# Attention output projection split into two per-token-tile PSUM pieces, with the image pipeline's slot order and semaphore counts reworked

A Trainium2 kernel in raw Bass, reviewed for correctness before it was run.

## The reference

~~~python
import numpy as np
import jax
import jax.numpy as jnp
def _softmax(x, axis=-1):
    return jax.nn.softmax(x, axis=axis)
def _gelu(x):
    return jax.nn.gelu(x, approximate=True)
def _silu(x):
    return jax.nn.silu(x)
def _sigmoid(x):
    return jax.nn.sigmoid(x)
def _layernorm(x, axis=-1, eps=1e-05):
    m = jnp.mean(x, axis=axis, keepdims=True)
    v = jnp.var(x, axis=axis, keepdims=True)
    return (x - m) / jnp.sqrt(v + eps)
def _scatter_add(tgt, idx, src, axis=0):
    return tgt.at[idx].add(src)
def _segment_sum(src, seg, n):
    return jax.ops.segment_sum(src, seg, n)
kernel_name = 'mk_vit_tower_cls_d1_tok_img768_r4_33856c'
def setup_inputs(seed: int=0):
    np.random.seed(seed)
    _w = jnp.asarray
    def _rec_inputs():
        import jax
        import jax.numpy as jnp
        _rk = jax.random.key(seed)
        x = 7.57192e-06 + 1.00007 * jax.random.normal(jax.random.fold_in(_rk, 1), (64, 224, 224, 3), jnp.float32)
        cls_tok = 0.02 * jax.random.normal(jax.random.fold_in(_rk, 5), (1, 1, 192), jnp.float32)
        return (x, cls_tok)
    x, cls_tok = _rec_inputs()
    def _L0_tok_setup():
        import jax, jax.numpy as jnp
        import numpy as np
        IMG = 224
        P = 16
        HP = P // 2
        D = 192
        C_IN = 3
        B = 64
        def _crop_shift_pad(images, oh, ow):
            th = IMG - HP
            tw = IMG - HP
            out = jnp.zeros_like(images)
            return out.at[:, oh:oh + th, ow:ow + tw, :].set(images[:, oh:oh + th, ow:ow + tw, :])
        key = jax.random.key(seed)
        k1, k2 = jax.random.split(key, 2)
        images = jax.random.normal(k1, (B, IMG, IMG, C_IN), dtype=jnp.float32)
        pvs = P * P * C_IN * 5
        W = jax.random.normal(k2, (pvs, D), dtype=jnp.float32) * 0.02
        b = jnp.zeros((D,), dtype=jnp.float32)
        return {'images': images, 'W': W, 'b': b}
    _L0_tok_all = _L0_tok_setup()
    _L0_tok_in = {k: v for k, v in _L0_tok_all.items() if k in ('W', 'b')}
    del _L0_tok_all
    def _L0_attn_setup():
        import jax, jax.numpy as jnp
        import numpy as np
        QUAT = 4
        QMAX = float(2 ** QUAT - 1)
        HEADS = 12
        DIM_HEAD = 64
        def ste_round(x):
            return x + jax.lax.stop_gradient(jnp.round(x) - x)
        def fake_quant(q, s, z):
            zr = ste_round(z)
            return s * (jnp.clip(ste_round(q / s) + zr, 0.0, QMAX) - zr)
        key = jax.random.key(seed)
        k0, k1, k2, k3 = jax.random.split(key, 4)
        B, N, dim = (4, 512, 192)
        inner = HEADS * DIM_HEAD
        x = jax.random.normal(k0, (B, N, dim), jnp.float32)
        ww1 = jax.random.normal(k1, (3 * inner, dim), jnp.float32) * 0.02
        ww2 = jax.random.normal(k2, (dim, inner), jnp.float32) * 0.02
        bb2 = jax.random.normal(k3, (dim,), jnp.float32) * 0.02
        f = jnp.float32
        return {'x': x, 'ww1': ww1, 'ww2': ww2, 'bb2': bb2, 'sx1': f(0.27), 'zx1': f(8.0), 'sw1': f(0.0107), 'zw1': f(8.0), 'sq': f(0.15), 'zq': f(8.0), 'sk': f(0.15), 'zk': f(8.0), 'sa': f(1.0 / 15.0), 'za': f(0.0), 'sv': f(0.15), 'zv': f(8.0), 'sx2': f(0.05), 'zx2': f(8.0), 'sw2': f(0.0107), 'zw2': f(8.0)}
    _L0_attn_all = _L0_attn_setup()
    _L0_attn_in = {k: v for k, v in _L0_attn_all.items() if k in ('ww1', 'ww2', 'bb2', 'sx1', 'zx1', 'sw1', 'zw1', 'sq', 'zq', 'sk', 'zk', 'sa', 'za', 'sv', 'zv', 'sx2', 'zx2', 'sw2', 'zw2')}
    del _L0_attn_all
    def _L0_ffn_setup():
        import jax, jax.numpy as jnp
        import numpy as np
        EPS_NORM = 1e-06
        EPS_Q = 1e-05
        def rmsnorm(x, g):
            return x * jax.lax.rsqrt(jnp.mean(x * x, axis=-1, keepdims=True) + EPS_NORM) * g
        def activation_quant(x):
            scale = 127.0 / jnp.maximum(jnp.max(jnp.abs(x), axis=-1, keepdims=True), EPS_Q)
            return jnp.clip(jnp.round(x * scale), -128, 127) / scale
        def weight_quant(w):
            scale = 1.0 / jnp.maximum(jnp.mean(jnp.abs(w)), EPS_Q)
            return jnp.clip(jnp.round(w * scale), -1, 1) / scale
        def bitlinear(x, w, g):
            x_norm = rmsnorm(x, g)
            x_q = x_norm + jax.lax.stop_gradient(activation_quant(x_norm) - x_norm)
            w_q = w + jax.lax.stop_gradient(weight_quant(w) - w)
            return jnp.einsum('bsd,od->bso', x_q, w_q)
        key = jax.random.key(seed)
        k1, k2, k3 = jax.random.split(key, 3)
        B, S, D, H = (8, 1024, 192, 512)
        x = jax.random.normal(k1, (B, S, D), dtype=jnp.float32)
        w_in = jax.random.normal(k2, (2 * H, D), dtype=jnp.float32) * 0.002
        w_out = jax.random.normal(k3, (D, H), dtype=jnp.float32) * 0.002
        g_in = jnp.ones((D,), dtype=jnp.float32)
        g_out = jnp.ones((H,), dtype=jnp.float32)
        return {'x': x, 'w_in': w_in, 'g_in': g_in, 'w_out': w_out, 'g_out': g_out}
    _L0_ffn_all = _L0_ffn_setup()
    _L0_ffn_in = {k: v for k, v in _L0_ffn_all.items() if k in ('w_in', 'g_in', 'w_out', 'g_out')}
    del _L0_ffn_all
    return {'x': x, 'cls_tok': cls_tok, 'L0_tok_W': _L0_tok_in['W'], 'L0_tok_b': _L0_tok_in['b'], 'L0_attn_ww1': _L0_attn_in['ww1'], 'L0_attn_ww2': _L0_attn_in['ww2'], 'L0_attn_bb2': _L0_attn_in['bb2'], 'L0_attn_sx1': _L0_attn_in['sx1'], 'L0_attn_zx1': _L0_attn_in['zx1'], 'L0_attn_sw1': _L0_attn_in['sw1'], 'L0_attn_zw1': _L0_attn_in['zw1'], 'L0_attn_sq': _L0_attn_in['sq'], 'L0_attn_zq': _L0_attn_in['zq'], 'L0_attn_sk': _L0_attn_in['sk'], 'L0_attn_zk': _L0_attn_in['zk'], 'L0_attn_sa': _L0_attn_in['sa'], 'L0_attn_za': _L0_attn_in['za'], 'L0_attn_sv': _L0_attn_in['sv'], 'L0_attn_zv': _L0_attn_in['zv'], 'L0_attn_sx2': _L0_attn_in['sx2'], 'L0_attn_zx2': _L0_attn_in['zx2'], 'L0_attn_sw2': _L0_attn_in['sw2'], 'L0_attn_zw2': _L0_attn_in['zw2'], 'L0_ffn_w_in': _L0_ffn_in['w_in'], 'L0_ffn_g_in': _L0_ffn_in['g_in'], 'L0_ffn_w_out': _L0_ffn_in['w_out'], 'L0_ffn_g_out': _L0_ffn_in['g_out']}
def reference(x, cls_tok, L0_tok_W, L0_tok_b, L0_attn_ww1, L0_attn_ww2, L0_attn_bb2, L0_attn_sx1, L0_attn_zx1, L0_attn_sw1, L0_attn_zw1, L0_attn_sq, L0_attn_zq, L0_attn_sk, L0_attn_zk, L0_attn_sa, L0_attn_za, L0_attn_sv, L0_attn_zv, L0_attn_sx2, L0_attn_zx2, L0_attn_sw2, L0_attn_zw2, L0_ffn_w_in, L0_ffn_g_in, L0_ffn_w_out, L0_ffn_g_out):
    import jax
    import jax.numpy as jnp
    def _L0_tok_ref(images, W, b):
        import jax, jax.numpy as jnp
        import numpy as np
        IMG = 224
        P = 16
        HP = P // 2
        D = 192
        C_IN = 3
        B = 64
        def _crop_shift_pad(images, oh, ow):
            th = IMG - HP
            tw = IMG - HP
            out = jnp.zeros_like(images)
            return out.at[:, oh:oh + th, ow:ow + tw, :].set(images[:, oh:oh + th, ow:ow + tw, :])
        offsets = [(0, 0), (HP, 0), (0, HP), (HP, HP)]
        concat = jnp.concatenate([images] + [_crop_shift_pad(images, oh, ow) for oh, ow in offsets], axis=-1)
        Bn, _, _, C = concat.shape
        g = IMG // P
        x = concat.reshape(Bn, g, P, g, P, C)
        x = x.transpose(0, 1, 3, 2, 4, 5).reshape(Bn, g * g, P * P * C)
        return x @ W + b
    def _L0_attn_ref(x, ww1, ww2, bb2, sx1, zx1, sw1, zw1, sq, zq, sk, zk, sa, za, sv, zv, sx2, zx2, sw2, zw2):
        import jax, jax.numpy as jnp
        import numpy as np
        QUAT = 4
        QMAX = float(2 ** QUAT - 1)
        HEADS = 12
        DIM_HEAD = 64
        def ste_round(x):
            return x + jax.lax.stop_gradient(jnp.round(x) - x)
        def fake_quant(q, s, z):
            zr = ste_round(z)
            return s * (jnp.clip(ste_round(q / s) + zr, 0.0, QMAX) - zr)
        B, N, dim = x.shape
        scale = DIM_HEAD ** (-0.5)
        qkv = fake_quant(x, sx1, zx1) @ fake_quant(ww1, sw1, zw1).T
        q, k, v = jnp.split(qkv, 3, axis=-1)
        def split_heads(t):
            return t.reshape(B, N, HEADS, DIM_HEAD).transpose(0, 2, 1, 3)
        q, k, v = map(split_heads, (q, k, v))
        dots = jnp.einsum('bhnd,bhmd->bhnm', fake_quant(q, sq, zq), fake_quant(k, sk, zk)) * scale
        a = jax.nn.softmax(dots, axis=-1)
        out = jnp.einsum('bhnm,bhmd->bhnd', fake_quant(a, sa, za), fake_quant(v, sv, zv))
        out = out.transpose(0, 2, 1, 3).reshape(B, N, HEADS * DIM_HEAD)
        return fake_quant(out, sx2, zx2) @ fake_quant(ww2, sw2, zw2).T + bb2
    def _L0_ffn_ref(x, w_in, g_in, w_out, g_out):
        import jax, jax.numpy as jnp
        import numpy as np
        EPS_NORM = 1e-06
        EPS_Q = 1e-05
        def rmsnorm(x, g):
            return x * jax.lax.rsqrt(jnp.mean(x * x, axis=-1, keepdims=True) + EPS_NORM) * g
        def activation_quant(x):
            scale = 127.0 / jnp.maximum(jnp.max(jnp.abs(x), axis=-1, keepdims=True), EPS_Q)
            return jnp.clip(jnp.round(x * scale), -128, 127) / scale
        def weight_quant(w):
            scale = 1.0 / jnp.maximum(jnp.mean(jnp.abs(w)), EPS_Q)
            return jnp.clip(jnp.round(w * scale), -1, 1) / scale
        def bitlinear(x, w, g):
            x_norm = rmsnorm(x, g)
            x_q = x_norm + jax.lax.stop_gradient(activation_quant(x_norm) - x_norm)
            w_q = w + jax.lax.stop_gradient(weight_quant(w) - w)
            return jnp.einsum('bsd,od->bso', x_q, w_q)
        h = bitlinear(x, w_in, g_in)
        up, gate = jnp.split(h, 2, axis=-1)
        y = jax.nn.silu(gate) * up
        return bitlinear(y, w_out, g_out)
    h = _L0_tok_ref(x, L0_tok_W, L0_tok_b)
    h = jnp.concatenate([jnp.broadcast_to(cls_tok, (h.shape[0], 1, h.shape[2])), h], axis=1)
    h = h + _L0_attn_ref(_layernorm(h, axis=-1), L0_attn_ww1, L0_attn_ww2, L0_attn_bb2, L0_attn_sx1, L0_attn_zx1, L0_attn_sw1, L0_attn_zw1, L0_attn_sq, L0_attn_zq, L0_attn_sk, L0_attn_zk, L0_attn_sa, L0_attn_za, L0_attn_sv, L0_attn_zv, L0_attn_sx2, L0_attn_zx2, L0_attn_sw2, L0_attn_zw2)
    h = h + _L0_ffn_ref(_layernorm(h, axis=-1), L0_ffn_w_in, L0_ffn_g_in, L0_ffn_w_out, L0_ffn_g_out)
    return h
_drawn_inputs = setup_inputs
def setup_inputs(seed=0):
    import zlib
    import numpy as np
    out = dict(_drawn_inputs(seed))
    spreads = {'L0_tok_b': (0.0, 0.1), 'L0_ffn_g_in': (1.0, 0.6), 'L0_ffn_g_out': (1.0, 0.6)}
    factors = {'cls_tok': 21.392, 'L0_attn_bb2': 3.611, 'L0_ffn_w_in': 8.0, 'L0_ffn_w_out': 8.0}
    for name, (base, spread) in spreads.items():
        noise = np.random.default_rng([zlib.crc32(name.encode()), seed]).standard_normal(out[name].shape)
        drawn = base * np.exp(spread * noise) if base else spread * noise
        out[name] = jnp.asarray(drawn.astype(out[name].dtype))
    for name, factor in factors.items():
        out[name] = (out[name] * factor).astype(out[name].dtype)
    return out
~~~

## The kernel before

This version passed the check below.

Parts that the change does not touch are left out, as marked.

~~~python
import concourse.bass as bass
from concourse import mybir
from contextlib import ExitStack
def vit_tower_kernel(nc, xt, w_tok, tok_b, cls_tok, w1t, w2t, bb2, quant, w_in_t, g_in, w_out_t, g_out,
                     h_res, x_int, h_att, out):
    fp32, bf16, i16, i32 = mybir.dt.float32, mybir.dt.bfloat16, mybir.dt.int16, mybir.dt.int32
    ALU = mybir.AluOpType
    ACT = mybir.ActivationFunctionType
    AX = mybir.AxisListType
    B, N, D = out.shape
    HEADS, DH = 12, 64
    INNER = HEADS * DH
    KH = D // 2
    TOK = [(0, 128), (128, N - 128)]
    R1 = N - 128
    GRID = 14
    KC = 6
    HB = B // 2
    HID = g_out.shape[0]
    PACK = 6
    LN_EPS, RMS_EPS, Q_EPS = 1e-5, 1e-6, 1e-5
    SX1, ZX1, SW1, ZW1, SQ, ZQ, SK, ZK, SA, ZA, SV, ZV, SX2, ZX2, SW2, ZW2 = range(16)
    ctx = ExitStack()
    with ctx:
        def sb(name, shape, dt):
            return ctx.enter_context(nc.sbuf_tensor(name, shape, dt))
        def sem(name):
            return ctx.enter_context(nc.semaphore(name))
# ... lines 29 to 36 left out
        psum = ctx.enter_context(nc.psum_tensor("psum", [128, 8, 512], fp32))
# ... lines 38 to 48 left out
        F_Q, F_K, F_V, F_EXP, F_O, F_Y = range(6)
# ... lines 50 to 93 left out
        s_quant = sem("quant_loaded")
        s_apart = {e: sem(f"waited_{n}") for n, e in enumerate(
            (nc.sync.engine, nc.vector.engine, nc.gpsimd.engine))}
        s_wraw = sem("wraw_loaded")
# ... lines 98 to 146 left out
        INSIDE, TOP, BOTTOM, LEFT, RIGHT = 4, 1, 7, 3, 5
        CORNERS = [(0, 2), (6, 8)]
        P_IN = GRID - 2
        N_PACKS = P_IN + 5
        LAST = P_IN + 4
        STORES = 16 * (2 * PACK * (N_PACKS - 1) + 2 * 5)
        CONST_STEPS = 19
        MIXED = (1, 4)
        def weight_of(cls, chunk):
            quadrants = [(2 * chunk + half) // 3 for half in range(2)]
            hy, hxs = quadrants[0] // 2, [q % 2 for q in quadrants]
            row, col = cls // 3, cls % 3
            by_row = int((row == 0 and hy == 0) or (row == 2 and hy == 1))
            if col == 2 and chunk in MIXED:
                return wmix[:, MIXED.index(chunk), by_row, :]
            by_col = int((col == 0 and 0 in hxs) or (col == 2 and 1 in hxs))
            return weff[:, 2 * by_row + by_col, chunk, :]
        def folds():
            for c in range(KC):
                halves = [(2 * c + half) // 3 for half in range(2)]
                parts = [(0, 128)] if c not in MIXED else [(0, 64), (64, 128)]
                for (p0, p1), quadrant in zip(parts, halves):
                    hy, hx = quadrant // 2, quadrant % 2
                    by_none, by_col, by_row = [wraw[p0:p1, c, 1 + y + 2 * x, :]
                                               for y, x in ((hy, hx), (hy, 1 - hx), (1 - hy, hx))]
                    w = [weff[p0:p1, k, c, :] for k in range(4)]
                    mix = [wmix[p0:p1, MIXED.index(c), k, :] for k in range(2)] if c in MIXED else None
                    if c in MIXED and hx == 1:
                        both, col = mix[1], mix[0]
                        same = [(w[3], w[2]), (w[1], w[0])]
                    else:
                        both, col = w[3], w[1]
                        same = [(mix[1], w[2]), (mix[0], w[0])] if mix else []
                    yield both, wraw[p0:p1, c, 0, :], by_none
                    yield w[2], both, by_col
                    yield col, both, by_row
                    for dst, src in same:
                        yield dst, src, None
        FOLDS = len(list(folds()))
        def pack_rows(s, last):
            return B if last and s == 2 else 128
        SLOTS = [[("o", 1, -1), ("xt", 0, 1)],
                 [("qk", 0, 1), ("qk", 1, 1), ("qk", 2, 1)],
                 [("o", 2, -1), ("qk", 3, 1)],
                 [("qk", 4, 1), ("qk", 5, 1), ("v", 0, 1)],
                 [("o", 0, 0), ("y", 0, -1)],
                 [("v", 1, 1), ("v", 2, 1), ("v", 3, 1)]]
        PIECES = [p for slot in SLOTS for p in slot]
        PER = {"xt": 1, "qk": 6, "v": 4, "o": 3, "y": 1}
        NP = len(PIECES)
        def exists(b, d):
            return not isinstance(b, int) or 0 <= b + d < B
        def nth(kind, k, image):
            return PER[kind] * image + k + 1
        def bank_of(par, n):
            return 6 + (NP * par + n) % 2
        def before(b, n):
            back, m = 0, n - 2
            while back < 3:
                if m < 0:
                    back, m = back + 1, m + NP
                bb = b - back
                kind, k, d = PIECES[m]
                if exists(bb, d) and not (isinstance(bb, int) and bb < -1):
                    return kind, nth(kind, k, bb + d)
                m -= 2
            return None
        ORD = [0, 2, 1, 3]
# ... lines 215 to 217 left out
        NT = B * N // 128
        RT = B * N - NT * 128
        NPAIR = NT // 2 + 1
        LAGS = 6
# ... lines 222 to 264 left out
        def over_images(eng, step):
# ... lines 266 to 270 left out
            for b in range(B - 3, B + 1):
                step(b, b % 2)
        def dst_rows(dram, y, x, half, along_x):
            t0 = 1 + y * GRID + x
            img = dram[half * HB:(half + 1) * HB, :, :]
# ... lines 276 to 279 left out
        def _(sp):
            sp.dma_start(wraw[:, :, :, :], w_tok).then_inc(s_wraw, 16)
            sp.dma_start(sc[:, :], quant.partition_broadcast(128)).then_inc(s_quant, 16)
            for dst, src in ((tokb, tok_b), (bb2b, bb2), (ginb, g_in), (goutb, g_out)):
                sp.dma_start(dst[:, :], src.partition_broadcast(128)).then_inc(s_bias, 16)
            sp.dma_start(clsb[:, :], cls_tok.partition_broadcast(B)).then_inc(s_bias, 16)
            def load_pack(i, last=False):
                for s in range(2 if last else PACK):
                    wait_apart(sp, s_emb, PACK * i + s - PACK + 1)
                    sp.dma_start(xring[:, s, :], xt[bass.ds(PACK * i + s, 1), :, :]
                                 .rearrange("a p n -> p (a n)")).then_inc(s_x[s], 16)
            load_pack(0)
            with sp.Fori(1, P_IN) as i:
                load_pack(i)
            weights = [w1t, w2t, w_in_t, w_out_t]
            for n, i in enumerate(range(P_IN, LAST)):
                load_pack(i)
                wait_apart(sp, s_stage_free, n)
                if n == 0:
                    sp.wait_ge(s_weffe, FOLDS)
                    sp.wait_ge(s_weff0, 4)
                w = weights[n]
                sp.dma_start(stage[0:w.shape[0], 0:w.shape[1]], w).then_inc(s_stage_in, 16)
            load_pack(LAST, last=True)
            sp.wait_ge(s_st1, STORES)
            def load_xq(image, par):
                for t, (t0, r) in enumerate(TOK):
                    sp.dma_start(xq[0:r, par, t, :], x_int[bass.ds(image, 1), t0:t0 + r, :]
                                 .rearrange("a n d -> (a n) d")).then_inc(s_xq[par], 16)
            def image_step(b, par):
                nxt = 1 - par
                if exists(b, 2):
                    wait_apart(sp, full["xt"], b + 1)
                    load_xq(b + 2, par)
                if exists(b, 1):
                    wait_apart(sp, s_h2, b)
                    for t, (t0, r) in enumerate(TOK):
                        sp.dma_start(hin[0:r, nxt, t, :], h_res[bass.ds(b + 1, 1), t0:t0 + r, :]
                                     .rearrange("a n d -> (a n) d")).then_inc(s_hin[nxt], 16)
                if exists(b, -1) and not (isinstance(b, int) and b < 0):
                    wait_apart(sp, s_h2, b)
                    for t, (t0, r) in enumerate(TOK):
                        sp.dma_start(h_att_img[bass.ds(b - 1, 1), t0:t0 + r, :]
                                     .rearrange("a n d -> (a n) d"), h2[0:r, nxt, t, :])\
                          .then_inc(s_h2st[nxt], 16)
            load_xq(0, 0)
            over_images(sp, image_step)
            for p in range(2):
                sp.wait_ge(s_h2st[p], 32 * (B // 2))
            def pair_step(t, par):
                if at := pair_of(t)(0):
                    r, n = at
                    wait_apart(sp, s_t["zc"], t - 1)
                    sp.dma_start(tin[0:r, par, 0:n, :], pair_rows(h_att, t, r, n)).then_inc(s_t3[par], 16)
            over_pairs(sp, pair_step)
            for p in range(2):
                sp.wait_ge(s_t3o[p], loads_of(NPAIR - 1 - (NPAIR - 1 - p) % 2, p))
        @block.scalar
        def _(act):
            def store(i, y, x, half, s, along_x):
                for src, dram in ((hp, h_res), (xb, x_int)):
                    act.dma_start(dst_rows(dram, y, x, half, along_x),
                                  src[:, s, :]).then_inc(s_st1, 16)
            def store_pack(i, y, x, along_x):
                act.wait_ge(s_xb, i + 1)
                act.wait_ge(s_hp, i + 1)
                for s in range(PACK):
                    g, half = s // 2, s % 2
                    if along_x:
                        store(i, y, x + 4 * g, half, s, True)
                    else:
                        store(i, y + 4 * g, x, half, s, False)
# ... lines 352 to 360 left out
            for src, dram in ((hp, h_res), (xb, x_int)):
                for c, (y, x) in enumerate(corners):
                    p0 = (c % 2) * B
                    act.dma_start(dram[:, 1 + y * GRID + x, :], src[p0:p0 + B, c // 2, :]).then_inc(s_st1, 16)
                act.dma_start(dram[:, 0, :], src[0:B, 2, :]).then_inc(s_st1, 16)
            def read_piece(b, par, n):
                kind, k, d = PIECES[n]
                if not exists(b, d) or (isinstance(b, int) and b + d < 0):
                    return
                im, bank = b + d, bank_of(par, n)
                act.wait_ge(full[kind], nth(kind, k, im))
                if kind == "xt":
                    wait(act, full["v"], 4 * im)
                    src = psum[0:KH, bank, :].bitcast(bf16)[:, 0:2 * (N + 1)]\
                        .rearrange("p (c n) -> p c n", c=2)[:, :, 0:N]
                    act.activation(xT[:, :, :], src, ACT.Copy).then_inc(evac[kind], 1)
                elif kind == "qk":
                    if k in (0, 3):
                        wait(act, s_qkb, 2 * im - 1 + k // 3)
                    act.activation(qki[:, 2 * k:2 * k + 2, :], psum[:, bank, 0:2 * N]
                                   .rearrange("p (c n) -> p c n", c=2), ACT.Copy,
                                   scale=fac[:, F_Q:F_Q + 1] if k < 3 else fac[:, F_K:F_K + 1])\
                       .then_inc(evac[kind], 1)
                elif kind == "v":
                    t, half = k // 2, k % 2
                    r, W = TOK[t][1], INNER // 2
                    if k == 0:
                        wait(act, s_vb, im)
                    act.activation(vi[0:r, t, half * W:(half + 1) * W], psum[0:r, bank, 0:W], ACT.Copy,
                                   scale=fac[0:r, F_V:F_V + 1]).then_inc(evac[kind], 1)
                elif kind == "y":
                    wait(act, s_h2, im)
                    act.activation(att[:, 0, :], psum[:, bank, 0:D], ACT.Copy, scale=fac[:, F_Y:F_Y + 1])
                    act.activation(att[0:R1, 1, :], psum[0:R1, bank, D:2 * D], ACT.Copy,
                                   scale=fac[0:R1, F_Y:F_Y + 1]).then_inc(evac[kind], 1)
                else:
                    if k == 0:
                        wait(act, s_ob, im)
                    act.activation(oi[:, 2 * k:2 * k + 2, :], psum[:, bank, 0:2 * N]
                                   .rearrange("p (c n) -> p c n", c=2), ACT.Copy,
                                   scale=fac[:, F_O:F_O + 1]).then_inc(evac[kind], 1)
            act.wait_ge(s_step, CONST_STEPS)
            def image_step(b, par):
                n = 0
                for u in range(U1):
                    U = U1 * b + u
                    if exists(b, 0):
                        r = TOK[u % 2][1]
                        act.wait_ge(s_scores, U + 1)
                        wait(act, s_pi, U - 1)
                        act.activation(ex[0:r, u % 2, :, :].rearrange("p (a h) n -> p a h n", a=2),
                                       psum[0:r, 2 * (u % 2):2 * (u % 2) + 2, 0:2 * N]
                                       .rearrange("p a (h n) -> p a h n", h=2), ACT.Exp,
                                       scale=fac[0:r, F_EXP:F_EXP + 1]).then_inc(s_exp, 1)
                    if exists(b, 0) and u >= 2 or exists(b, -1) and u < 2 and not (isinstance(b, int) and b < 0):
                        G = (3 * b + u // 2 - 1)
                        gp = (par + u // 2 + 1) % 2
                        t0, r = TOK[u % 2]
                        w = 128 if u % 2 == 0 else R1 + 1
                        act.wait_ge(s_pt, U - 1)
                        wait(act, full["o"], G - 1)
                        src = psum[:, 4 + u % 2, :].bitcast(bf16)[:, 0:8 * w]\
                            .rearrange("p (h c q) -> p h c q", h=4, c=2)[:, :, :, 0:r]
                        act.activation(pT[:, gp, :, :, t0:t0 + r], src, ACT.Copy).then_inc(s_ptr, 1)
                    for _ in SLOTS[u]:
                        read_piece(b, par, n)
                        n += 1
            over_images(act, image_step)
            def pair_step(t, par):
# ... lines 430 to 442 left out
                if at := pair(2):
                    r, n = at
                    for a in range(n):
                        act.wait_ge(s_t["hid"], 2 * (t - 2) + a + 1)
                        wait(act, s_t["y"], 2 * (t - 3) + a + 1)
                        act.activation(silu[0:r, a, :], psum[0:r, 2 * a + 1, :], ACT.Silu,
                                       scale=pt[0:r, 0, par, F_, a:a + 1]).then_inc(s_t["silu"], 1)
                if at := pair(3):
                    r, n = at
# ... lines 452 to 495 left out
        def _(pool):
            nc.gpsimd.memset(ident[:, :], 0.0).then_inc(s_stepp, 1)
            nc.gpsimd.memset(ones[:, :], 1.0).then_inc(s_stepp, 1)
            nc.gpsimd.memset(neg_half[:, :], -0.5).then_inc(s_stepp, 1)
            nc.gpsimd.memset(pb[:, :, :, :], 0.0).then_inc(s_stepp, 1)
            nc.gpsimd.memset(vi[:, :, :], 0.0).then_inc(s_stepp, 1)
            pool.wait_ge(s_stepp, 5)
            nc.gpsimd.affine_select(out=ident[:, :], in_=ident[:, :], compare_op=ALU.not_equal, fill=1.0,
                                    base=0, pattern=[[-1, 128]], channel_multiplier=1).then_inc(s_stepp, 1)
            pool.wait_ge(s_wraw, 16)
            for count, (dst, one, two) in enumerate(folds()):
                if two is None:
                    pool.wait_ge(s_weff0, 4)
                    nc.gpsimd.tensor_copy(dst, one).then_inc(s_weffe, 1)
                else:
                    nc.gpsimd.tensor_tensor(dst, one, two, ALU.add).then_inc(s_weffe, 1)
                pool.wait_ge(s_weffe, count + 1)
            pool.wait_ge(s_bias, 80)
            pool.wait_ge(s_step, CONST_STEPS)
            def pack_factors(i, k, s0, s1, r):
                wait_apart(pool, s_mv, k + 1)
                nc.gpsimd.tensor_scalar(ve[0:r, s0:s1], mv[0:r, s0:s1, 1], LN_EPS, None, ALU.add)\
                    .then_inc(s_ve, 1)
                wait_apart(pool, s_ve, k + 1)
                nc.gpsimd.tensor_tensor(rstd[0:r, s0:s1], ve[0:r, s0:s1], neg_half[0:r, s0:s1], ALU.pow)\
                    .then_inc(s_rstd, 1)
                wait_apart(pool, s_rstd, k + 1)
                nc.gpsimd.tensor_scalar(rs[0:r, s0:s1], rstd[0:r, s0:s1], inv[0:r, SX1:SX1 + 1], None, ALU.mult)\
                    .then_inc(s_rs, 1)
                nc.gpsimd.tensor_tensor(hp[0:r, s0:s1, :], hb[0:r, s0:s1, :],
                                        bb2b[0:r, :].unsqueeze(1).to_broadcast([r, s1 - s0, D]), ALU.add)\
                    .then_inc(s_hp, 1)
            def store_done(i):
                wait_apart(pool, s_st1, 16 * 2 * PACK * i)
            pack_factors(0, 0, 0, PACK, 128)
            with pool.Fori(1, P_IN + 4) as i:
                store_done(i)
                pack_factors(i, i, 0, PACK, 128)
            store_done(LAST)
            for s in range(3):
                pack_factors(LAST, LAST + s, s, s + 1, pack_rows(s, True))
            def hin_count(image, par):
                return 32 * ((image - par) // 2 + 1) if isinstance(image, int) else 16 * (image - par) + 32
            def h2_count(image, par):
                return 32 * ((image - par) // 2) if isinstance(image, int) else 16 * (image - par)
            def image_step(b, par):
                if exists(b, -1):
                    nxt = 1 - par
                    wait_apart(pool, s_hin[nxt], hin_count(b - 1, nxt))
                    if not isinstance(b, int) or b > 2:
                        wait_apart(pool, s_h2st[nxt], h2_count(b - 1, nxt))
                    pool.wait_ge(evac["y"], b)
                    nc.gpsimd.tensor_tensor(h2[:, nxt, 0, :], hin[:, nxt, 0, :], att[:, 0, :], ALU.add)
                    nc.gpsimd.tensor_tensor(h2[0:R1, nxt, 1, :], hin[0:R1, nxt, 1, :], att[0:R1, 1, :], ALU.add)\
                        .then_inc(s_h2, 1)
            over_images(pool, image_step)
            def pair_step(t, par):
                pair, oth, g = pair_of(t), 1 - par, nc.gpsimd
                if at := pair(3):
                    r, n = at
                    wait_apart(pool, s_t["square"], t - 2)
                    wait_apart(pool, s_t["y_factors"], t - 4)
                    g.tensor_scalar(val(1, oth, MS, r, n), val(1, oth, T_, r, n), 1.0 / HID, RMS_EPS,
                                    ALU.mult, ALU.add).then_inc(s_t["yms"], 1)
                    pool.wait_ge(s_t["yms"], t - 2)
                    g.tensor_tensor(val(1, oth, RMS, r, n), val(1, oth, MS, r, n), neg_half[0:r, 0:n], ALU.pow)\
                        .then_inc(s_t["y_rms"], 1)
                if at := pair(0):
                    r, n = at
                    wait_apart(pool, s_t["mean_var"], t + 1)
                    wait_apart(pool, s_t["x_factors"], t - 1)
                    g.tensor_scalar(val(0, par, MS, r, n), mv3[0:r, par, 0:n, 1], 1.0 + RMS_EPS,
                                    LN_EPS * RMS_EPS, ALU.mult, ALU.add).then_inc(s_t["vareps"], 1)
                    pool.wait_ge(s_t["vareps"], t + 1)
                    g.tensor_tensor(val(0, par, RMS, r, n), val(0, par, MS, r, n), neg_half[0:r, 0:n], ALU.pow)\
                        .then_inc(s_t["x_rms"], 1)
                if at := pair(2):
                    r, n = at
                    for a in range(n):
                        pool.wait_ge(s_t["y"], 2 * (t - 2) + a + 1)
                        if a == 0:
                            wait(pool, s_t["yi"], t - 3)
                        g.tensor_tensor(yg[0:r, par, a, :], yy[0:r, a, :], goutb[0:r, :], ALU.mult)\
                            .then_inc(s_t["yg"], 1)
            over_pairs(pool, pair_step)
        @block.vector
        def _(dve):
            v = nc.vector
            dve.wait_ge(s_wraw, 16)
            for k in range(1, 5):
                v.tensor_tensor(weff[:, 0, :, :], wraw[:, :, 0, :] if k == 1 else weff[:, 0, :, :],
                                wraw[:, :, k, :], ALU.add).then_inc(s_weff0, 1)
                dve.wait_ge(s_weff0, k)
            dve.wait_ge(s_quant, 16)
# ... lines 590 to 620 left out
            def slot_stats(k, s, r, cls_row=False):
                if cls_row:
                    v.tensor_copy(hb[0:r, s, :], clsb[0:r, :]).then_inc(s_h, 1)
                else:
                    dve.wait_ge(s_emb, k + 1)
                    v.tensor_tensor(hb[0:r, s, :], psum[0:r, s, 0:D], tokb[0:r, :], ALU.add).then_inc(s_h, 1)
                dve.wait_ge(s_h, k + 1)
                v.bn_stats(st[0:r, s, :], hb[0:r, s, :]).then_inc(s_st, 1)
# ... lines 629 to 648 left out
            with dve.Fori(1, P_IN) as i:
                pack_step(i)
            def quantise_weight(n, rows, cols, dst, scale, low, high):
                v.tensor_scalar(stage_i[0:rows, 0:cols], stage[0:rows, 0:cols], scale, None, ALU.mult)\
                    .then_inc(s_stage_free, 1)
# ... lines 654 to 687 left out
            def image_step(b, par):
                nxt = 1 - par
                for u in range(U1):
                    U = U1 * b + u
                    p, r = u % 2, TOK[u % 2][1]
                    if exists(b, 0):
                        dve.wait_ge(s_exp, U + 1)
                        v.tensor_reduce(zsum[0:r, p, :], ex[0:r, p, :, :], AX.X, ALU.add).then_inc(s_zsum, 1)
                    if exists(b, 0 if u else -1):
                        rb = TOK[1 - p][1]
                        dve.wait_ge(s_pi, U)
                        wait(dve, s_pt, U - 3)
                        clip(pb[0:rb, (u - 1) % 3, :, 0:N], pi[0:rb, 1 - p, :, 0:N], None, rb, ZA)\
                            .then_inc(s_pb, 1)
                    if exists(b, 0):
                        dve.wait_ge(s_zsum, U + 1)
                        v.reciprocal(zinv[0:r, p, :], zsum[0:r, p, :]).then_inc(s_zinv, 1)
                    if u == 0 and exists(b, 0):
                        dve.wait_ge(evac["v"], 4 * (b + 1))
                        wait(dve, full["o"], 3 * (b - 1))
                        clip(vb[:, par, :, :], vi[:, :, :], None, 128, ZV).then_inc(s_vb, 1)
                    if u == 3 and exists(b, -1) and not (isinstance(b, int) and b < 0):
                        dve.wait_ge(evac["o"], 3 * b)
                        wait(dve, full["y"], b - 1)
                        clip(ob[:, :, 0:N], oi[:, :, :], None, 128, ZX2).then_inc(s_ob, 1)
                    if u in (2, 4) and exists(b, 1):
                        half = 0 if u == 2 else 1
                        dve.wait_ge(evac["qk"], 6 * (b + 1) + 3 * (half + 1))
                        wait(dve, s_scores, 6 * b)
                        clip(qkb[:, nxt, 6 * half:6 * half + 6, 0:N], qki[:, 6 * half:6 * half + 6, :], None,
                             128, (ZQ, ZK)[half]).then_inc(s_qkb, 1)
                    if exists(b, 0):
                        dve.wait_ge(s_zinv, U + 1)
                        v.scalar_tensor_tensor(pi[0:r, p, :, 0:N], ex[0:r, p, :, :], inv[0:r, SA:SA + 1],
                                               zinv[0:r, p, :].unsqueeze(2).to_broadcast([r, 4, N]),
                                               ALU.mult, ALU.mult).then_inc(s_pi, 1)
            over_images(dve, image_step)
            def factors(which, x, t, j, par, r, n):
                step, done = s_t[x + "_step"], s_t[x + "_factors"]
                V = lambda k: val(which, par, k, r, n)
                dve.wait_ge(s_t[x + "_rms"], j + 1)
                wait(dve, s_t[x + "_amax"] if which else s_t["amax"], j + 1)
                v.tensor_tensor(V(T_), V(RMS), V(MAX), ALU.mult).then_inc(step, 1)
                dve.wait_ge(step, 3 * j + 1)
                v.tensor_scalar(V(A127), V(T_), Q_EPS, 1.0 / 127.0, ALU.max, ALU.mult).then_inc(step, 1)
# ... lines 733 to 808 left out
        def _(pe):
# ... lines 810 to 833 left out
            for s, pair in enumerate(CORNERS):
                pe.wait_ge(s_x[s], 16 * N_PACKS)
                pe.wait_ge(s_h, PACK * (LAST - 1) + s + 1)
                for side, cls in enumerate(pair):
                    last = tile(s, cls, side * B, B)
                last.then_inc(s_emb, 1)
            pe.wait_ge(s_h, PACK * LAST + 3)
            pe.wait_ge(s_wq, 4)
            def product(b, par, n):
# ... lines 843 to 847 left out
                if prior := before(b, n):
                    wait(pe, evac[prior[0]], prior[1])
                if kind == "xt":
                    pe.wait_ge(s_xq[ip], xq_count(im, ip))
                    dst = psum[0:KH, bank, :].bitcast(bf16)[:, 0:2 * (N + 1)]\
                        .rearrange("p (c n) -> p c n", c=2)
                    for c in range(2):
                        for t, (t0, r) in enumerate(TOK):
                            last = nc.tensor.transpose(dst[:, c, t0:t0 + r],
                                                       xq[0:r, ip, t, c * KH:(c + 1) * KH], ident[0:r, 0:r])
                elif kind == "qk":
                    if k == 0:
                        pe.wait_ge(evac["xt"], im + 1)
                    for j in range(2):
                        ch = (2 * k + j) * 128
                        for c in range(2):
                            last = mm(psum[:, bank, j * N:(j + 1) * N], w1b[:, c, ch:ch + 128], xT[:, c, :],
                                      start=(c == 0), stop=(c == 1))
                elif kind == "v":
                    t, half = k // 2, k % 2
                    t0, r = TOK[t]
                    W = INNER // 2
                    for c in range(2):
                        last = mm(psum[0:r, bank, 0:W], xT[:, c, t0:t0 + r],
                                  w1b[:, c, 2 * INNER + half * W:2 * INNER + (half + 1) * W],
                                  start=(c == 0), stop=(c == 1))
                elif kind == "o":
                    G = 3 * im + k
                    gp = (ip + k) % 2
                    pe.wait_ge(s_ptr, 2 * G + 2)
                    pe.wait_ge(s_vb, im + 1)
                    for i in range(4):
                        head, j, po = 4 * k + i, ORD.index(i), (i % 2) * DH
                        dst = psum[po:po + DH, bank, (i // 2) * N:(i // 2 + 1) * N]
                        mm(dst, vb[:, ip, 0, head * DH:(head + 1) * DH], pT[:, gp, j, 0, 0:N],
                           start=True, stop=False)
                        last = mm(dst, vb[0:R1, ip, 1, head * DH:(head + 1) * DH], pT[0:R1, gp, j, 1, 0:N],
                                  start=False, stop=True)
                else:
                    pe.wait_ge(s_ob, im + 1)
                    for t, (t0, r) in enumerate(TOK):
                        for c in range(6):
                            last = mm(psum[0:r, bank, t * D:(t + 1) * D], ob[:, c, t0:t0 + r], w2b[:, c, :],
                                      start=(c == 0), stop=(c == 5))
                last.then_inc(full[kind], 1)
            def xq_count(image, par):
                return 32 * ((image - par) // 2 + 1) if isinstance(image, int) else 16 * (image - par) + 32
            def image_step(b, par):
                n = 0
                for u in range(U1):
                    U = U1 * b + u
                    if exists(b, 0) and u >= 2 or exists(b, -1) and u < 2 and not (isinstance(b, int) and b < 0):
                        r = TOK[u % 2][1]
                        w = 128 if u % 2 == 0 else R1 + 1
                        pe.wait_ge(s_pb, U - 1)
                        wait(pe, s_ptr, U - 3)
                        dst = psum[:, 4 + u % 2, :].bitcast(bf16)[:, 0:8 * w]\
                            .rearrange("p (h c q) -> p h c q", h=4, c=2)
                        for j in range(4):
                            for c in range(2):
                                last = nc.tensor.transpose(dst[:, j, c, 0:r],
                                                           pb[0:r, (u - 2) % 3, j, c * 128:(c + 1) * 128],
                                                           ident[0:r, 0:r])
                        last.then_inc(s_pt, 1)
                    if exists(b, 1 if u == 5 else 0):
                        w, ip = (u + 1) % U1, par if u < 5 else 1 - par
                        t0, r = TOK[w % 2]
                        if u == 5:
                            pe.wait_ge(s_qkb, 2 * b + 4)
                        wait(pe, s_exp, U)
                        for i in range(4):
                            head, po = 4 * (w // 2) + i, (i % 2) * DH
                            c = head // 2
                            last = mm(psum[0:r, 2 * (w % 2) + i % 2, (i // 2) * N:(i // 2 + 1) * N],
                                      qkb[po:po + DH, ip, c, t0:t0 + r], qkb[po:po + DH, ip, 6 + c, 0:N],
                                      start=True, stop=True)
                        last.then_inc(s_scores, 1)
                    for _ in SLOTS[u]:
                        product(b, par, n)
                        n += 1
            over_images(pe, image_step)
            pe.wait_ge(evac["y"], B)
            def pair_step(t, par):
                pair = pair_of(t)
                if at := pair(2):
                    r, n = at
                    pe.wait_ge(s_t["xb"], t - 1)
                    wait(pe, s_t["xT_read"], t - 2)
                    dst = psum[0:KH, 4, :].bitcast(bf16)[:, 0:512].rearrange("p (a c n) -> p a c n", a=2, c=2)
                    for a in range(n):
                        for c in range(2):
                            last = nc.tensor.transpose(dst[:, a, c, 0:r], zb3[0:r, a, c * KH:(c + 1) * KH],
                                                       ident[0:r, 0:r])
                    last.then_inc(s_t["xT_summed"], 1)
                if at := pair(4):
                    r, n = at
                    pe.wait_ge(s_t["yb"], t - 3)
                    wait(pe, s_t["yT_read"], t - 4)
                    dst = psum[:, 5, :].bitcast(bf16).rearrange("p (a c n) -> p a c n", a=2, c=4)
                    for a in range(n):
                        for c in range(4):
                            last = nc.tensor.transpose(dst[:, a, c, 0:r], yb3[0:r, a, c * 128:(c + 1) * 128],
                                                       ident[0:r, 0:r])
                    last.then_inc(s_t["yT_summed"], 1)
                if at := pair(2):
                    r, n = at
                    pe.wait_ge(s_t["xT_read"], t - 1)
                    for a in range(n):
                        wait(pe, s_t["y"], 2 * (t - 3) + a + 1)
                        for half in (1, 0):
                            for c in range(2):
                                last = mm(psum[0:r, 2 * a + half, :], zT3[:, a, c, 0:r],
                                          winb[:, c, half * HID:(half + 1) * HID],
                                          start=(c == 0), stop=(c == 1))
                        last.then_inc(s_t["hid"], 1)
                if at := pair(4):
                    r, n = at
                    pe.wait_ge(s_t["yT_read"], t - 3)
                    wait(pe, s_t["o_ready"], t - 4)
                    for a in range(n):
                        for c in range(4):
                            last = mm(psum[0:r, 6, a * D:(a + 1) * D], yT3[:, a, c, 0:r], woutb[:, c, :],
                                      start=(c == 0), stop=(c == 3))
                    last.then_inc(s_t["o_summed"], 1)
            over_pairs(pe, pair_step)
def kernel(**inputs):
# ... lines 974 to 977 left out
    B, IMG, _, C = x.shape
    P, G = 16, 14
    D = inputs["L0_tok_W"].shape[1]
# ... lines 981 to 1005 left out
    aps = [nc.dram_tensor(k, a.shape, mybir.dt.from_np(a.dtype), kind="ExternalInput").ap()
           for k, a in arrays.items()]
    N = G * G + 1
    h_res = nc.dram_tensor("h_res", (B, N, D), mybir.dt.float32, kind="Internal").ap()
    x_int = nc.dram_tensor("x_int", (B, N, D), mybir.dt.bfloat16, kind="Internal").ap()
    h_att = nc.dram_tensor("h_att", (B, N, D), mybir.dt.float32, kind="Internal").ap()
    out = nc.dram_tensor("out", (B, N, D), mybir.dt.float32, kind="ExternalOutput").ap()
# ... lines 1013 to 1016 left out
~~~

## The change

The output projection of an image used to be one piece that filled both token tiles into one PSUM bank. It becomes two pieces, y0 and y1, each with its own bank turn, evacuation and residual add, so that the residual add for the first tile can start earlier and the banks turn over more evenly. The Q, K and V products are spread again over the six slots: v0 moves forward to slot 1, qk2 to slot 2, and qk3 to qk5 fill slot 3. The Vector engine quantises Q at u = 3 instead of u = 2, and every count on `full["y"]`, `evac["y"]` and `s_h2` is doubled.

~~~diff
--- before.py
+++ after.py
@@ -185,15 +185,15 @@
         FOLDS = len(list(folds()))
         def pack_rows(s, last):
             return B if last and s == 2 else 128
         SLOTS = [[("o", 1, -1), ("xt", 0, 1)],
-                 [("qk", 0, 1), ("qk", 1, 1), ("qk", 2, 1)],
-                 [("o", 2, -1), ("qk", 3, 1)],
-                 [("qk", 4, 1), ("qk", 5, 1), ("v", 0, 1)],
+                 [("qk", 0, 1), ("qk", 1, 1), ("v", 0, 1)],
+                 [("o", 2, -1), ("qk", 2, 1)],
+                 [("qk", 3, 1), ("qk", 4, 1), ("qk", 5, 1)],
                  [("o", 0, 0), ("y", 0, -1)],
-                 [("v", 1, 1), ("v", 2, 1), ("v", 3, 1)]]
+                 [("y", 1, -1), ("v", 1, 1), ("v", 2, 1), ("v", 3, 1)]]
         PIECES = [p for slot in SLOTS for p in slot]
-        PER = {"xt": 1, "qk": 6, "v": 4, "o": 3, "y": 1}
+        PER = {"xt": 1, "qk": 6, "v": 4, "o": 3, "y": 2}
         NP = len(PIECES)
         def exists(b, d):
             return not isinstance(b, int) or 0 <= b + d < B
         def nth(kind, k, image):
@@ -311,14 +311,14 @@
                 if exists(b, 2):
                     wait_apart(sp, full["xt"], b + 1)
                     load_xq(b + 2, par)
                 if exists(b, 1):
-                    wait_apart(sp, s_h2, b)
+                    wait_apart(sp, s_h2, 2 * b)
                     for t, (t0, r) in enumerate(TOK):
                         sp.dma_start(hin[0:r, nxt, t, :], h_res[bass.ds(b + 1, 1), t0:t0 + r, :]
                                      .rearrange("a n d -> (a n) d")).then_inc(s_hin[nxt], 16)
                 if exists(b, -1) and not (isinstance(b, int) and b < 0):
-                    wait_apart(sp, s_h2, b)
+                    wait_apart(sp, s_h2, 2 * b)
                     for t, (t0, r) in enumerate(TOK):
                         sp.dma_start(h_att_img[bass.ds(b - 1, 1), t0:t0 + r, :]
                                      .rearrange("a n d -> (a n) d"), h2[0:r, nxt, t, :])\
                           .then_inc(s_h2st[nxt], 16)
@@ -388,12 +388,12 @@
                         wait(act, s_vb, im)
                     act.activation(vi[0:r, t, half * W:(half + 1) * W], psum[0:r, bank, 0:W], ACT.Copy,
                                    scale=fac[0:r, F_V:F_V + 1]).then_inc(evac[kind], 1)
                 elif kind == "y":
-                    wait(act, s_h2, im)
-                    act.activation(att[:, 0, :], psum[:, bank, 0:D], ACT.Copy, scale=fac[:, F_Y:F_Y + 1])
-                    act.activation(att[0:R1, 1, :], psum[0:R1, bank, D:2 * D], ACT.Copy,
-                                   scale=fac[0:R1, F_Y:F_Y + 1]).then_inc(evac[kind], 1)
+                    r = TOK[k][1]
+                    wait(act, s_h2, 2 * im - 1 + k)
+                    act.activation(att[0:r, k, :], psum[0:r, bank, 0:D], ACT.Copy,
+                                   scale=fac[0:r, F_Y:F_Y + 1]).then_inc(evac[kind], 1)
                 else:
                     if k == 0:
                         wait(act, s_ob, im)
                     act.activation(oi[:, 2 * k:2 * k + 2, :], psum[:, bank, 0:2 * N]
@@ -543,12 +543,12 @@
                     nxt = 1 - par
                     wait_apart(pool, s_hin[nxt], hin_count(b - 1, nxt))
                     if not isinstance(b, int) or b > 2:
                         wait_apart(pool, s_h2st[nxt], h2_count(b - 1, nxt))
-                    pool.wait_ge(evac["y"], b)
-                    nc.gpsimd.tensor_tensor(h2[:, nxt, 0, :], hin[:, nxt, 0, :], att[:, 0, :], ALU.add)
-                    nc.gpsimd.tensor_tensor(h2[0:R1, nxt, 1, :], hin[0:R1, nxt, 1, :], att[0:R1, 1, :], ALU.add)\
-                        .then_inc(s_h2, 1)
+                    for t, (_, r) in enumerate(TOK):
+                        pool.wait_ge(evac["y"], 2 * b - 1 + t)
+                        nc.gpsimd.tensor_tensor(h2[0:r, nxt, t, :], hin[0:r, nxt, t, :], att[0:r, t, :], ALU.add)\
+                            .then_inc(s_h2, 1)
             over_images(pool, image_step)
             def pair_step(t, par):
                 pair, oth, g = pair_of(t), 1 - par, nc.gpsimd
                 if at := pair(3):
@@ -707,12 +707,12 @@
                         wait(dve, full["o"], 3 * (b - 1))
                         clip(vb[:, par, :, :], vi[:, :, :], None, 128, ZV).then_inc(s_vb, 1)
                     if u == 3 and exists(b, -1) and not (isinstance(b, int) and b < 0):
                         dve.wait_ge(evac["o"], 3 * b)
-                        wait(dve, full["y"], b - 1)
+                        wait(dve, full["y"], 2 * b - 2)
                         clip(ob[:, :, 0:N], oi[:, :, :], None, 128, ZX2).then_inc(s_ob, 1)
-                    if u in (2, 4) and exists(b, 1):
-                        half = 0 if u == 2 else 1
+                    if u in (3, 4) and exists(b, 1):
+                        half = 0 if u == 3 else 1
                         dve.wait_ge(evac["qk"], 6 * (b + 1) + 3 * (half + 1))
                         wait(dve, s_scores, 6 * b)
                         clip(qkb[:, nxt, 6 * half:6 * half + 6, 0:N], qki[:, 6 * half:6 * half + 6, :], None,
                              128, (ZQ, ZK)[half]).then_inc(s_qkb, 1)
@@ -884,12 +884,12 @@
                         last = mm(dst, vb[0:R1, ip, 1, head * DH:(head + 1) * DH], pT[0:R1, gp, j, 1, 0:N],
                                   start=False, stop=True)
                 else:
                     pe.wait_ge(s_ob, im + 1)
-                    for t, (t0, r) in enumerate(TOK):
-                        for c in range(6):
-                            last = mm(psum[0:r, bank, t * D:(t + 1) * D], ob[:, c, t0:t0 + r], w2b[:, c, :],
-                                      start=(c == 0), stop=(c == 5))
+                    t0, r = TOK[k]
+                    for c in range(6):
+                        last = mm(psum[0:r, bank, 0:D], ob[:, c, t0:t0 + r], w2b[:, c, :],
+                                  start=(c == 0), stop=(c == 5))
                 last.then_inc(full[kind], 1)
             def xq_count(image, par):
                 return 32 * ((image - par) // 2 + 1) if isinstance(image, int) else 16 * (image - par) + 32
             def image_step(b, par):
@@ -925,9 +925,9 @@
                     for _ in SLOTS[u]:
                         product(b, par, n)
                         n += 1
             over_images(pe, image_step)
-            pe.wait_ge(evac["y"], B)
+            pe.wait_ge(evac["y"], 2 * B)
             def pair_step(t, par):
                 pair = pair_of(t)
                 if at := pair(2):
                     r, n = at
~~~

## The check

The check is the build for the chip, then a run in the instruction-level simulator with its race detector on. The run must end, and the outputs must be finite and agree with the reference within bounds. The ways it can end:

A. it passes
B. a data race: two accesses to the same memory (SBUF, PSUM or DRAM) that nothing orders, a PSUM bank conflict among them
C. a semaphore race: a wait that different increments can meet, or an increment or clear that is not ordered with a wait and can change what the wait sees
D. deadlock or hang: instructions wait on each other for ever, whether the build finds the cycle, the simulator stops, or the run times out
E. NaN or inf turns up in an output or on the way
F. wrong values: finite, but they differ from the reference by more than the check allows
G. a read of memory that was never written or still holds another tile's data, or an access out of bounds
H. the build refuses the kernel: no space, an operand or instruction that the hardware rules do not allow, or a check of the builder such as low-precision accumulation
I. the chip stops the program with an error

## The review, before the run

**PSUM banks 6 and 7.** `NP` goes from 15 to 16, so `bank_of` no longer alternates with image parity: even n uses bank 6 and odd n bank 7. `before` steps back by 2 and wraps by `NP`, so it stays on the same parity.

The order is now o1, xt, qk0, qk1, v0, o2, qk2, qk3, qk4, qk5, o0, y0, y1, v1, v2, v3. The steady-state priors are:
- y0 (n=11) waits for qk5.
- y1 (n=12) waits for o0.
- v1 waits for y0, and v2 waits for y1.
- The next image's o1 waits for v2, and its xt for v3.

Edge steps checked:
- b=-1: v2 skips y1 and o0 and finds qk4.
- b=0: qk0 skips the missing o1 and finds v2 of image 0; v2 finds o0.
- b=B-1: o2 wraps to v3 of image B-1; y0 finds o2.
- b=B: o1 finds y1 of image B-2, o2 finds y0 of image B-2, y0 finds o2, y1 finds o1.

Within each kind, pieces still appear in ascending k per image, so `nth` matches increment order. PE and ACT both advance n for every piece, existing or not, so they agree on the bank.

**y counts.** PE and ACT each increment twice per image.
- Pool waits `2 * b - 1 + t` for image b-1: 2(b-1)+1, then 2(b-1)+2. Correct.
- ACT overwrites `att[0:r, k, :]` after `s_h2` reaches `2 * im - 1 + k`, which is pool's add k of image im-1. Correct; it is -1 at im=0, like the existing `s_qkb` wait.
- SP's `2 * b` covers both adds of image b-1 before `hin` is refilled and `h2` stored.
- DVE's `2 * b - 2` covers both y products of image b-2 before `ob` is rewritten.
- PE's final `2 * B` follows the last y1, so banks are free for the pair phase.

Each of these semaphores is raised by one in-order engine.

**xT.** ACT rewrites it after `full["v"]` reaches 4·im. v3 is still the last reader in PE order, and qk0's `evac["xt"]` wait still precedes v0.

**vi.** v0 now lands in slot 1 and waits `s_vb >= b+1`, raised by DVE at u=0 of the same step. That DVE work needs the exp at u=0 and, from step b-1, v pieces and PE's `s_pt` and `full["o"]` counts. There is no cycle.

**qki and qkb.** The Q clip at u=3 waits for 6(b+1)+3, met by qk2 in ACT slot 2. The K clip at u=4 waits for 6(b+1)+6, met by qk5 in slot 3. ACT's waits before qk0 (2b+1) and qk3 (2b+2) are met by step b-1's clips. PE at u=5 needs 2b+4, raised by DVE at u=4.

**Deadlock.** DVE at 6b+3 needs ACT's slot 2 and the exp that opens ACT iteration 6b+3. ACT's o0 and PE's y0 in slot 4 need only that DVE iteration's `ob` clip. ACT's y1 needs pool's previous image. SP may prefetch slightly later because y1 sits in slot 5, but xq for image b+2 is still requested a full image ahead. Every dependency points to earlier work.

**Accumulation and shapes.** Each y piece is one group of six matmuls, start at c=0, stop at c=5, into `psum[0:r, bank, 0:D]`; ACT reads the same region, with r=128 or 69. The Trainium skill's PSUM page says a group's first matmul clears the written bits of its bank and quadrants; no second group is open in that bank. Dtypes and arithmetic are unchanged.

**Least trusted.** The elided helpers and pair-phase code: a count there still tied to one y increment per image would be released early. The final PE wait was updated, and the visible SP, ACT, pool and DVE users all agree.

Chances: A 89%, B 3%, C 1%, D 3%, E 0.5%, F 1.5%, G 1%, H 0.9%, I 0.1%.

Forecast: A.

## The result

The version passed the check.

## Which parts matter

Each of these was run through the same check:

- the change without its part at lines 320 to 395 (from `wait_apart(sp, s_h2, b)`) of the kernel before: failed with a data race ("RaceCondition: Single-core race (core 0) / WRITE(att) without proper synchronization with prior op READ(att) which is Pool instruction #120, but this WRITE is only synchronized with Pool instructions through #119. / Prior Instruction I-1796 :  PL TensorTensor wait:S[y_read]>=1 out=[dt.float32@h2_set:[[768, 128], [1, 192]]] in=[dt.float32@hin_set:[[768, 128], [1, 192]], dt.float32@att_set:[[384, 128], [1, 192]]] op=AluOpType.add  update:S[h2_ready]++1")
- the change without its part at lines 547 to 550 (from `pool.wait_ge(evac["y"], b)`) of the kernel before: read memory that it had not written, or went out of bounds ("RuntimeError: Attempt to read data for sbuf tensor att (id: 58) accessed memory that's uninitialized")
- the change without its part at lines 888 to 929 (from `for t, (t0, r) in enumerate(TOK):`) of the kernel before: passed the check

## Why

**The `att` handshake.** This is what the change rebuilt, and the runs decide it. `evac["y"]` now rises twice per image on ACT, and `s_h2` rises twice per image on Pool.
- Pool waits `2 * b - 1 + t` before the add for tile t of image b-1. For b=1 that is 1, then 2.
- ACT waits `wait(act, s_h2, 2 * im - 1 + k)` before it overwrites `att[0:r, k, :]`. That is add k of image im-1.

*Old SP wait before the `h2` store and old ACT part put back: failed.* Each of the two y pieces then evacuates both tiles behind `wait(act, s_h2, im)`. The tool names a Pool add that waits `S[y_read]>=1`. With `2 * b - 1 + t` equal to 1, this is b=1, t=0: the first add of image 0.
- y0 of image 1 would wait for `s_h2` to reach 1, which this add raises.
- So the unordered write should be ACT's second evacuation for image 0, whose wait value is 0. The tool does not name the write's trip.
- In the full version y1 writes only `att[0:r, 1, :]`, so it cannot touch what that add reads.

*Old Pool part put back: failed.* `pool.wait_ge(evac["y"], b)` with b=1 is met by y0 alone, while Pool's second add already reads `att[0:R1, 1, :]`. The simulator reported uninitialised `att`.

**Banks 6 and 7.** `NP` is now 16, so even n uses bank 6 and odd n bank 7. `before` steps by 2 and wraps by `NP`, so it names the previous piece of that bank. y0 (n=11) waits for qk5, y1 (n=12) for o0, v1 for y0, and v2 for y1. A prior older than that piece could let PE write under ACT's read (not run).

**The moved pieces.**
- v0 in slot 1 still waits `wait(act, s_vb, im)` before it overwrites `vi`. That clip is raised at DVE's u=0 of the same step.
- The Q clip at `u == 3` finds qk2 in slot 2. The K clip at `u == 4` finds qk5 in slot 3. PE's `2 * b + 4` at u=5 follows both.

**`hin`, `h2` and `ob`.** SP's `2 * b` covers both adds of image b-1. DVE's `2 * b - 2` covers both products of image b-2 before `ob` is rewritten. Halving the DVE count alone was not run.

**What the check does not see.** The third run put back PE's old product and its final `pe.wait_ge(evac["y"], B)`, and it passed. Read from the code:
- Each piece then computes both tiles into its bank, tile 1 at columns D to 2D.
- ACT's y1 reads `psum[0:r, bank, 0:D]`, so tokens 128 to 196 receive the product of tokens 0 to 68.

A likely reason this passes lies in the reference. q and k have a spread near 0.28, so the scaled dots spread near 0.08 and softmax over 197 tokens is about 0.005. With `sa` = 1/15 and `za` = 0 a probability must reach about 1/30 to round above zero. Attention then quantises to zero, and the projection is zero for every token apart from `bb2`, which `hp` already carries. This is an estimate; no run printed the values.

So the pass does not prove that the split product serves the right tile. That rests on `t0, r = TOK[k]`, matched by `att[0:r, k, :]` on ACT.

The same run shows that `2 * B` is not needed to pass. The pair phase is probably ordered already: SP loads `h_att` only after all `s_h2st` stores, and PE waits for `s_t["xb"]`. Part of that chain is left out above.

## On a chip

The PSUM page of the Trainium skill counts collisions by bank and quadrant rather than by address, so on a chip banks 6 and 7 depend on the `before` and `full` waits holding under real timing. The run with PE's part put back passed although the code then feeds the second tile the wrong product, so a chip run on these inputs would also need another value test of the projection.

## The review in hindsight

The forecast was right. The deciding step was the y count: pool's "2(b-1)+1, then 2(b-1)+2" against ACT's "pool's add k of image im-1". Two of the runs with a part left out put back old code on one side of this handshake and fail, one as a race on `att` and one as an uninitialised read of it. The bank walk, with its edge steps, also holds when recounted.

There is one real gap. The review disposed of wrong values with "Dtypes and arithmetic are unchanged" and gave F 1.5%, without asking whether this check could see the projection at all. The reference lets it be estimated beforehand: near-uniform softmax over 197 tokens, rounded with step 1/15, should give zeros. Low odds on F were still correct, but probably in part for a reason the review did not give.

It also named, correctly, the updated final PE wait under the least trusted place. The run with that wait back at `B` passed, so the check does not depend on that update. The remark that ACT's o0 and PE's y0 "need only that DVE iteration's `ob` clip" is loose: o0 also needs `s_ptr`, and y0 also needs the evacuation of qk5. Neither changes the verdict.

## What to carry to other kernels

When one piece of a pipeline becomes two, recount both sides of its handshake: the consumer's wait must cover the half it reads, and the producer's wait must cover the reader of the half it overwrites. Leaving either side old failed here, one as a race and the other as an uninitialised read. Ask also whether the inputs let the check see the values that the changed code produces: an old PE product that the code shows feeding the wrong tile still passed, so a pass there speaks for the ordering more than for the indexing.
